# A change to a kernel

A Trainium2 kernel in raw Bass. Each change is traced through the code before it is run; then its result is given, and at the end why.

## The inputs

From the reference program:

~~~python
kernel_name = 'mk_adaln_ffn_d2_seqx_r8_3b3c16'
~~~

The reference program's inputs, by name, type and shape:

~~~text
x: float32 [32, 32, 256]
itok_B_0_7: int32 [32]
L0_cond_weights: float32 [8, 32, 32]
L0_ffn_Wr: float32 [8, 256]
L0_ffn_Wg: float32 [8, 176, 256]
L0_ffn_Wu: float32 [8, 176, 256]
L0_ffn_Wd: float32 [8, 256, 176]
L1_cond_Wg: float32 [256, 1024]
L1_cond_Wu: float32 [256, 1024]
L1_cond_Wd: float32 [1024, 256]
L1_cond_Ag: float32 [8, 256, 16]
L1_cond_Bg: float32 [8, 16, 1024]
L1_cond_Au: float32 [8, 256, 16]
L1_cond_Bu: float32 [8, 16, 1024]
L1_cond_Ad: float32 [8, 1024, 16]
L1_cond_Bd: float32 [8, 16, 256]
L1_ffn_router_w: float32 [16, 256]
L1_ffn_w_gate: float32 [16, 256, 176]
L1_ffn_w_up: float32 [16, 256, 176]
L1_ffn_w_down: float32 [16, 176, 256]
L1_ffn_sh_gate: float32 [256, 704]
L1_ffn_sh_up: float32 [256, 704]
L1_ffn_sh_down: float32 [704, 256]
L1_ffn_sh_gate_w: float32 [256, 1]
~~~

## The kernel

This version passes the check below. Parts that the changes do not touch are left out, as marked.

~~~python
from contextlib import ExitStack
import numpy as np
import concourse.bass as bass
from concourse import mybir
F32 = mybir.dt.float32
F32R = mybir.dt.float32r
BF16 = mybir.dt.bfloat16
I32 = mybir.dt.int32
U32 = mybir.dt.uint32
ALU = mybir.AluOpType
ACT = mybir.ActivationFunctionType
AX_X = mybir.AxisListType.X
P = 128
H = 256
KH = H // P
B, S = 32, 32
N = B * S
NT = N // P
HALF = N // 2
BG = P // S
SUBJ = 8
RANK = 16
I_EXP = 176
GRP = 16
GPE = I_EXP // GRP
E0, K0 = 8, 2
CAP = max(1, int(1.25 * (N * 2 / E0)))
E1, K1 = 16, 4
I_SH = 704
LOGIT1 = E1 + 2
I_COND = 1024
L0, COND, SH = 0, 1, 2
STAGES = (L0, COND, SH)
NC = {L0: E0 * I_EXP // P, COND: I_COND // P, SH: -(-I_SH // P)}
C0 = {st: sum(NC[o] for o in STAGES if o < st) for st in STAGES}
SLOT_TILES = N * K1 // P + E1 - 1
RING = 4
AHEAD = RING + 2
HALF_I = I_EXP // 2
GU_N = 2 * I_EXP
SLOT_COLS = SLOT_TILES + SLOT_TILES % 2
VALUES = 3
ROUTE_N = VALUES * SLOT_COLS
KIN = {st: KH + (st == COND) for st in STAGES}
MOUT = {st: KH + (st == COND) for st in STAGES}
WIDTH = {st: (2 * KIN[st] + MOUT[st]) * P for st in STAGES}
WMAX = max(WIDTH.values())
SH_TAIL = I_SH - (NC[SH] - 1) * P
assert 2 * SH_TAIL == P
SM_A = 0
SM_BD = SM_A + KH * 2 * P
SM_SPLIT = SM_BD + H
SM_R0 = 0
SM_R1 = SM_R0 + KH * E0
R_N = SM_R1 + KH * LOGIT1
WD_CUTS = (0, NT * ROUTE_N // (2 * H), -(-NT * (2 * ROUTE_N + SLOT_COLS) // (2 * H)), E1)
WD_EXPERTS = ((WD_CUTS[2], WD_CUTS[3]), (WD_CUTS[0], WD_CUTS[1]), (WD_CUTS[1], WD_CUTS[2]))
CS_ID, CS_TRI, CS_N = 0, P, 2 * P
CI_IOTA, CI_BLK, CI_AD = 0, E1, E1 + BG
CI_N = CI_AD + 4
CT_LT, CT_THR = 0, E1 * E1
CT_ROW = CT_THR + NT
CT_TILE = CT_ROW + P
CT_TOK = CT_TILE + SLOT_COLS
CT_N = CT_TOK + NT
W1_PIECES = NC[COND]
W1_EXP = E1 // W1_PIECES
SPLIT_EXP = 2
W1_SPLITS = E1 // SPLIT_EXP
def build(nc, d):
    with ExitStack() as ctx:
        def sb(name, shape, dt=F32):
            return ctx.enter_context(nc.sbuf_tensor(name, shape, dt))
        def sem(name):
            return ctx.enter_context(nc.semaphore(name))
        cst = sb("cst", [P, CS_N])
        cst0 = sb("cst0", [P, CI_N])
# ... lines 78 to 81 left out
        cst1 = sb("cst1", [P, CT_N])
        def sb_under(name, shape, dt):
            with nc.sbuf_tensor(name, shape, dt) as store:
                return store
        w1_raw = sb_under("w1_raw", [P, E1 * GU_N], F32)
        w1_lo = sb("w1_lo", [P, E1 * GU_N], F32R)
        w1_gu1 = sb("w1_gu1", [P, E1 * GU_N])
        oh_val_store = sb_under("oh_val_store", [P, 2 * NT * ROUTE_N], F32R)
        w1_dn = sb("w1_dn", [P, E1 * 2 * H])
        def carve(store, sizes):
            at, parts_of = 0, []
            for n in sizes:
                parts_of.append(store[:, at:at + n])
                at += n
            return parts_of
        comb_b0, comb_b1, combT, small = carve(w1_raw, [N, N, N, SM_SPLIT])
        wsel8, wblk, *prod = carve(w1_gu1, [NT * S * SUBJ, NT * P] + [HALF] * 4)
        wsel8 = wsel8.rearrange("p (t d j) -> p t d j", t=NT, d=S)
        wblk = wblk.rearrange("p (t b d) -> p t b d", t=NT, b=BG)
        comb_b = [comb_b0, comb_b1]
        x_tok, la = carve(w1_dn[:, WD_CUTS[2] * 2 * H:], [NT * H, 2 * N])
        _, oh_tile = carve(w1_dn, [2 * NT * ROUTE_N, NT * SLOT_COLS])
        x_tok = x_tok.rearrange("p (t h) -> p t h", t=NT)
        zeros = la
        la = la.rearrange("p (j n) -> p j n", j=2)
# ... lines 107 to 109 left out
        routers = sb("routers", [P, R_N])
        wsub = sb("wsub", [P, SUBJ, S])
        xT = sb("xT", [P, KH, N])
# ... lines 113 to 117 left out
        idx_t = sb("idx_t", [P, NT])
# ... lines 119 to 125 left out
        r_sum = sb("r_sum", [P, NT])
        r_rec = sb("r_rec", [P, NT])
        r_gate = sb("r_gate", [P, NT, E1])
        r_top = sb("r_top", [P, NT, 8])
        r_idx = sb("r_idx", [P, NT, 8], U32)
        r_idf = sb("r_idf", [P, NT, 8])
        r_oh = sb("r_oh", [P, K1, NT, E1])
        r_ohb = sb("r_ohb", [P, K0, NT, E0], BF16)
        r_kept = sb("r_kept", [P, K1, NT, E1])
        comb = sb("comb", [P, NT, E0])
        sg = sb("sg", [P, NT])
        sgT = sb("sgT", [NT, P])
        sg_b = sb("sg_b", [P, N])
        multi = sb("multi", [P, NT, E1], BF16)
        r_cmp = sb("r_cmp", [P, E1, E1])
        r_thr = sb("r_thr", [P, E1, NT])
        tiles = sb("tiles", [P, E1])
        ahead = sb("ahead", [P, E1])
        upto = sb("upto", [P, E1])
        first = sb("first", [P, E1])
# ... lines 146 to 183 left out
        def bank(name):
            return ctx.enter_context(nc.psum_tensor(name, [P, 512], F32))
        Y = [[bank(f"y{m}{s}") for s in range(2)] for m in range(KH)]
        GU = [[bank(f"gu{s}{j}") for j in range(2)] for s in range(2)]
        HA = GU[1]
        logit_ps, rank_ps, combT_ps = GU[1][0], Y[0][1], Y[1]
        ROUTE, turn_ps = GU[1]
        at = np.cumsum([0, NT * LOGIT1, NT * E1, E1, ROUTE_N])
        logit1_ps, rank1_ps, count_ps, slot_ps = (ROUTE[:, a:b] for a, b in zip(at[:-1].tolist(), at[1:].tolist()))
        xgT_ps = [GU[1][1][:, i * H:(i + 1) * H] for i in range(2)]
        gu_ps = [GU[0][i][:, 0:GU_N] for i in range(2)]
        hidT_ps = [GU[1][0][0:HALF_I, i * H:(i + 1) * H] for i in range(2)]
        out_ps = [Y[0][i][:, 0:H] for i in range(2)]
        s_in = {k: sem("in_" + k) for k in ("cst", "idx", "small", "wsub", "xtok0", "xtok1", "xT", "cst0", "cst1", "routers", "idx_t")}
        s_raw = [sem(f"raw_landed{i}") for i in range(2)]
        s_comb = [sem(f"comb_landed{i}") for i in range(2)]
        s_scr = sem("scratch_written")
        s_zero, s_yb = sem("zeros_ready"), sem("y_b_zeroed")
        s_w1, s_w1d = sem("w1_gate_up_landed"), sem("w1_down_landed")
        s_w1h, s_w1l = sem("w1_hi_ready"), sem("w1_lo_ready")
        s_x2t, s_x2c, s_x2 = sem("x2_turned"), sem("x2_in_sbuf"), sem("x2_in_dram")
        s_ohs, s_slot, s_ids = sem("slot_onehots"), sem("slots_done"), sem("ids_ready")
        s_sgp, s_sgt = sem("sg_turned"), sem("sg_turned_sbuf")
# ... lines 207 to 223 left out
        s_hh, s_hl = sem("hid_hi_done"), sem("hid_lo_done")
        s_chain = sem("dve_chain")
        s_soh, s_ws8 = sem("subjects_ready"), sem("half_selected")
        s_blk, s_xc = sem("wblk_ready"), sem("cond0_done")
        s_x1 = sem("x1_ready")
        s_actf, s_acth, s_actl = sem("act_f_ready"), sem("act_hi_ready"), sem("act_lo_ready")
        s_cb16 = sem("consts_ready")
        s_logit, s_lgc, s_rlg, s_exp = sem("logits_done"), sem("logits_read"), sem("shifted_ready"), sem("exp_done")
        s_oh, s_rank = sem("onehot_ready"), sem("rank_done")
        s_cmb, s_cmbT, s_cmbS = sem("comb_ready"), sem("combT_done"), sem("combT_in_sbuf")
        s_la, s_lam, s_lah, s_lal = sem("lora_done"), sem("lora_masked"), sem("lora_hi"), sem("lora_lo")
        s_bd, s_ha = sem("cond_done"), sem("lora_down_done")
        s_own = sem("experts_compared")
        s_gated, s_res = sem("shared_gated"), sem("residual_out")
        block = ctx.enter_context(nc.Block())
        def half(s):
            return slice(s * HALF, (s + 1) * HALF)
        COMB0 = [16 * len({r // I_EXP for r in range(c * P, (c + 1) * P)}) for c in range(2)]
        def pair(st, n, s):
            return GU[s if st == L0 or isinstance(n, int) and n == 2 * C0[COND] + 1 else 0]
        def run_tiles(eng, step):
            body = (SLOT_TILES - RING - AHEAD) // RING
            for i in range(RING):
                step(i, i)
            with eng.Fori(0, body) as r:
                for j in range(RING):
                    step(RING + j + RING * r, j)
            for i in range(RING + RING * body, SLOT_TILES):
                step(i, i % RING)
        def gu_cols(st):
            return slice(0, 2 * KIN[st] * P)
        def split_cols(q):
            return slice(q * SPLIT_EXP * GU_N, (q + 1) * SPLIT_EXP * GU_N)
        def dn_cols(st):
            return slice(2 * KIN[st] * P, WIDTH[st])
        def select_subject(eng, t):
            dim = [P, t.stop - t.start, S, SUBJ]
            return eng.tensor_tensor(wsel8[:, t], wsub[:].rearrange("p s d -> p d s").unsqueeze(1).broadcast_to(dim),
                                     subj_oh[:, t].unsqueeze(2).broadcast_to(dim), ALU.mult)
        def rows(tail):
            return slice(SH_TAIL if tail else 0, P)
        def tile(i):
            return bass.ds(i, 1)
        def isa(i, lo):
            return not isinstance(i, int) or i >= lo
        def below(i, hi):
            return not isinstance(i, int) or i < hi
        def run_chunks(eng, st, first, last, chunk):
            pairs = (last - first) // 2
            if pairs > 1:
                with eng.Fori(0, pairs) as i:
                    for k in range(2):
                        chunk(C0[st] + first + k + 2 * i, (C0[st] + first + k) % 2)
                first += 2 * pairs
            for c in range(first, last):
                chunk(C0[st] + c, (C0[st] + c) % 2)
        def wait_pos(eng, s, v):
            if not isinstance(v, int) or v > 0:
                eng.wait_ge(s, v)
        @block.sync
        def _(sp):
            sp.dma_start(idx_ti[:], d["idx_t"]).then_inc(s_in["idx_t"], 16)
            sp.dma_start(cst0[:], d["cst0"]).then_inc(s_in["cst0"], 16)
            sp.dma_start(wsub[:], d["wsub"]).then_inc(s_in["wsub"], 16)
            sp.dma_start(x_tok[:, 0:NT // 2], d["x_tok"][:, 0:NT // 2]).then_inc(s_in["xtok0"], 16)
            sp.dma_start(x_tok[:, NT // 2:], d["x_tok"][:, NT // 2:]).then_inc(s_in["xtok1"], 16)
            def raw(st, c, par):
                wait_pos(sp, s_w, c - 1)
                sp.dma_start(w_raw[par][:, 0:WIDTH[st]], d["w"][st][bass.ds(c - C0[st], 1)]
                             .rearrange("a p n -> (a p) n")).then_inc(s_raw[par], 16)
            def raw_first(st):
                for c in range(C0[st], C0[st] + 2):
                    raw(st, c, c % 2)
            def combs(st, c, par):
                wait_pos(sp, s_h, 2 * c - 2)
                sp.dma_start(comb_b[par][:],
                             d["scr"][bass.ds((c - C0[st]) * (P // GRP), P // GRP)]
                             .unsqueeze(1).broadcast_to([P // GRP, GRP, N])).then_inc(s_comb[par], 16)
            raw_first(L0)
            sp.dma_start(idx_i[:], d["idx"].broadcast_to([P, B])).then_inc(s_in["idx"], 16)
            sp.dma_start(cst[:], d["cst"]).then_inc(s_in["cst"], 16)
            sp.dma_start(routers[:], d["routers"]).then_inc(s_in["routers"], 16)
            sp.dma_start(small, d["small"]).then_inc(s_in["small"], 16)
            for c in range(2, 4):
                raw(L0, c, c % 2)
            sp.dma_start(xT[:], d["xT"]).then_inc(s_in["xT"], 16)
            sp.wait_ge(s_cmbS, 1)
            for c in range(2):
                for e in range(E0):
                    a, b = (min(max(r - c * P, 0), P) for r in (e * I_EXP, (e + 1) * I_EXP))
                    if a < b:
                        sp.dma_start(comb_b[c][a:b], combT[e:e + 1, :].unsqueeze(1).broadcast_to([1, b - a, N])
                                     ).then_inc(s_comb[c], 16)
            sp.dma_start(d["scr"].rearrange("(e g) n -> e g n", g=GPE),
                         combT[0:E0, :].unsqueeze(1).broadcast_to([E0, GPE, N])).then_inc(s_scr, 16)
            sp.wait_ge(s_scr, 16)
            def l0_chunk(c, par):
                combs(L0, c, par)
                raw(L0, c + 2, par)
            run_chunks(sp, L0, 2, NC[L0] - 2, l0_chunk)
            for c in range(NC[L0] - 2, NC[L0]):
                combs(L0, c, c % 2)
            sp.dma_start(cst1[:], d["cst1"]).then_inc(s_in["cst1"], 16)
            sp.wait_ge(s_zero, 1)
            sp.dma_start(d["y_b"].rearrange("(p t) h -> p (t h)", p=P), zeros).then_inc(s_yb, 16)
            raw_first(COND)
            sp.wait_ge(s_h, 2 * NC[L0])
            def w1_piece(k):
                n = W1_EXP * GU_N
                for j, w in enumerate((w1_raw, w1_gu1)):
                    sp.dma_start(w[:, bass.ds(k * n, n)], d["w1_gu"][:, bass.ds(j * E1 * GU_N + k * n, n)]
                                 ).then_inc(s_w1, 16)
            def cond_chunk(c, par):
                raw(COND, c, par)
                w1_piece(c - C0[COND])
# ... lines 339 to 349 left out
            def w1_dn_piece(k):
                w = slice(*(e * 2 * H for e in WD_EXPERTS[k]))
                sp.dma_start(w1_dn[0:HALF_I, w], d["w1_dn"][:, w]).then_inc(s_w1d, 16)
            w1_dn_piece(0)
            sp.wait_ge(s_sgt, 1)
# ... lines 355 to 372 left out
        def _(pool):
            nc.gpsimd.memset(zeros, 0.0).then_inc(s_zero, 1)
            pool.wait_ge(s_in["wsub"], 16)
            pool.wait_ge(s_soh, 1)
            select_subject(nc.gpsimd, slice(NT // 2, NT)).then_inc(s_ws8, 1)
            def low(st, c, par):
                for rounded, split, w in ((s_whi, s_wg, gu_cols(st)), (s_whd, s_w, dn_cols(st))):
                    pool.wait_ge(rounded, c + 1)
                    nc.gpsimd.tensor_tensor(w_lo[par][:, w], w_raw[par][:, w], w_hi[par][:, w].bitcast(F32),
                                            ALU.subtract).then_inc(split, 1)
            low(L0, 0, 0)
            low(L0, 1, 1)
# ... lines 385 to 391 left out
            def w1_low(q):
                pool.wait_ge(s_w1h, q + 1)
                w = split_cols(q)
                nc.gpsimd.tensor_tensor(w1_lo[:, w], w1_raw[:, w], w1_hi[:, w].bitcast(F32),
                                        ALU.subtract).then_inc(s_w1l, 1)
# ... lines 397 to 401 left out
            def hold(sem_of, v):
                pool.wait_ge(sem_of, v)
                pool.sem_inc(s_held, 1)
            def gather(i, j):
                hold(t_get, i + 1)
                nc.gpsimd.indirect_dma_start(xg[j], None, d["x2"], bass.IndirectOffsetOnAxis(ap=get[j][:], axis=0)
                                             ).then_inc(t_in[j], 16)
# ... lines 409 to 419 left out
            def step(i, j):
                scatter(i, j)
                if below(i, SLOT_TILES - AHEAD):
                    gather(i + AHEAD, (j + AHEAD) % RING)
# ... lines 424 to 434 left out
        def _(act):
            A = nc.scalar
            def round_gate_up(st, c, par):
                act.wait_ge(s_raw[par], 8 * (c - par) + 16)
                wait_pos(act, s_d if st == COND else s_u, 2 * c - 2)
                w = gu_cols(st)
                A.activation(w_hi[par][:, w], w_raw[par][:, w], ACT.Copy).then_inc(s_whi, 1)
            def round_down(st, c, par):
                wait_pos(act, s_d, 2 * c - 2)
                w = dn_cols(st)
                A.activation(w_hi[par][:, w], w_raw[par][:, w], ACT.Copy).then_inc(s_whd, 1)
            def round_weights(st, c, par):
                round_gate_up(st, c, par)
                round_down(st, c, par)
            def silu_of(st, n, s, tail=False):
                act.wait_ge(*((s_u, n + 1) if tail else (s_g, n + 1)))
                wait_pos(act, s_prod, n - 1)
                gate = pair(st, n, s)[s if tail else 0][0:SH_TAIL if tail else P]
                A.activation(silu[s][rows(tail)], gate, ACT.Silu).then_inc(s_silu, 1)
            def hid_high(st, n, s, tail=False):
                if st == L0:
                    act.wait_ge(s_h, n + 1)
                else:
                    act.wait_ge(s_prod, n + 1)
                wait_pos(act, s_d, n - 1)
                A.activation(hid_hi[s][rows(tail)], hid[s][rows(tail)], ACT.Copy).then_inc(s_hh, 1)
            def chunk_of(st, nxt=None):
                def chunk(c, par):
# ... lines 463 to 467 left out
                return chunk
            def units(st, first):
                run_chunks(act, st, first, NC[st] - 1, chunk_of(st))
                c = C0[st] + NC[st] - 1
                chunk_of(st, st + 1)(c, c % 2)
            round_weights(L0, 0, 0)
            round_weights(L0, 1, 1)
            for s in range(2):
                act.wait_ge(s_xc, s + 1)
                for m in range(KH):
                    A.activation(act_f[:, m, half(s)], Y[m][s][:], ACT.Copy).then_inc(s_actf, 1)
            for s in range(2):
                for m in range(KH):
                    act.wait_ge(s_actf, s * KH + m + 1)
                    A.activation(act_hi[:, m, half(s)], act_f[:, m, half(s)], ACT.Copy).then_inc(s_acth, 1)
            act.wait_ge(s_rlg, 1)
            A.activation(r_ex[:, :, 0:E0], r_lg[:, :, 0:E0], ACT.Exp).then_inc(s_exp, 1)
            for n in range(4):
                silu_of(L0, n, n % 2)
                if n == 2:
                    round_gate_up(L0, 2, 0)
            for n in range(4):
                hid_high(L0, n, n % 2)
            round_down(L0, 2, 0)
            units(L0, 2)
            for s in range(2):
                for m in range(KH):
                    act.wait_ge(s_x1, s * KH + m + 1)
                    A.activation(act_hi[:, m, half(s)], xT[:, m, half(s)], ACT.Copy).then_inc(s_acth, 1)
            for s in range(2):
                for j in range(2):
                    act.wait_ge(s_lam, 2 * s + j + 1)
                    A.activation(la_hi[:, j, half(s)], la[:, j, half(s)], ACT.Copy).then_inc(s_lah, 1)
            chunk_of(COND)(C0[COND], C0[COND] % 2)
            units(COND, 1)
            for s in range(2):
                act.wait_ge(s_lam, 4 + s + 1)
                A.activation(la_hi[:, 0, half(s)], la[:, 0, half(s)], ACT.Copy).then_inc(s_lah, 1)
            for s in range(2):
                act.wait_ge(s_bd, s + 1)
                for m in range(KH):
                    A.activation(act_hi[:, m, half(s)], Y[m][s][:], ACT.Copy).then_inc(s_acth, 1)
            for s in range(2):
                for m in range(KH):
                    act.wait_ge(s_actl, 4 * KH + s * KH + m + 1)
                    A.activation(act_f[:, m, half(s)], Y[m][s][:], ACT.Copy).then_inc(s_actf, 1)
            c = C0[SH]
            def turned(b):
                act.wait_ge(s_x2t, b + 1)
                A.activation(x_tok[:, 2 * b:2 * b + 2].rearrange("p t h -> p (t h)"), turn_ps[:],
                             ACT.Copy).then_inc(s_x2c, 1)
            def turned_in(i, par):
                act.wait_ge(t_xT, i + 1)
                if isa(i, 2):
                    act.wait_ge(t_gu, i - 1)
                A.activation(xgT_hi[par][:], xgT_ps[par][:, 0:P], ACT.Copy).then_inc(t_xh, 1)
                A.activation(xgT_1[par][:], xgT_ps[par][:, P:2 * P], ACT.Copy).then_inc(t_xTs, 1)
            def w1_high(q):
                if q == 0:
                    act.wait_ge(s_w1, 16 * KH * W1_PIECES)
                w = split_cols(q)
                A.activation(w1_hi[:, w], w1_raw[:, w], ACT.Copy).then_inc(s_w1h, 1)
            for n in range(2 * NC[SH]):
                s, k = n % 2, c + n // 2
# ... lines 532 to 538 left out
                if n == 0:
                    act.wait_ge(s_rlg, 2)
                    A.activation(r_ex[:], r_lg[:], ACT.Exp).then_inc(s_exp, 1)
                elif n <= 4:
                    turned(n - 1)
                elif n == 5:
                    act.wait_ge(s_sgp, 1)
                    A.activation(sgT[:], turn_ps[0:NT, 0:P], ACT.Copy).then_inc(s_sgt, 1)
                if 1 <= n <= W1_SPLITS:
                    w1_high(n - 1)
            def step(i, j):
                par = j % 2
                act.wait_ge(t_gu, i + 1)
                if isa(i, 2):
                    act.wait_ge(t_hd, i - 1)
                A.activation(t_silu[par], gu_ps[par][:, 0:I_EXP], ACT.Silu).then_inc(t_act, 1)
                if below(i, SLOT_TILES - 1):
                    turned_in(i + 1, 1 - par)
                if isinstance(i, int) and 1 <= i < 3:
                    act.wait_ge(s_bt, i)
                    for b in range(2):
                        t = (i - 1) * NT // 2 + 2 * b
                        A.activation(base[:, t:t + 2].rearrange("p t h -> p (t h)"), Y[b][i - 1][:],
                                     ACT.Copy).then_inc(s_bc, 1)
            run_tiles(act, step)
        @block.vector
        def _(dve):
            count = [0]
            def chain(ins):
                count[0] += 1
                ins.then_inc(s_chain, 1)
                dve.wait_ge(s_chain, count[0])
            V = nc.vector
            blkm = cst0[:, CI_BLK:CI_BLK + BG]
            dve.wait_ge(s_in["idx_t"], 16)
            chain(V.tensor_copy(idx_t[:], idx_ti[:]))
            dve.wait_ge(s_in["cst0"], 16)
            V.tensor_tensor(subj_oh[:], cst0[:, CI_IOTA:CI_IOTA + SUBJ].unsqueeze(1).broadcast_to([P, NT, SUBJ]),
                            idx_t[:].unsqueeze(2).broadcast_to([P, NT, SUBJ]), ALU.is_equal).then_inc(s_soh, 1)
            dve.wait_ge(s_soh, 1)
            dve.wait_ge(s_in["wsub"], 16)
            for q in range(4):
                t = slice(q * NT // 4, (q + 1) * NT // 4)
# ... lines 582 to 586 left out
                dim = [P, NT // 4, BG, S]
                V.tensor_tensor(wblk[:, t], wsel[:, t].unsqueeze(2).broadcast_to(dim),
                                blkm.unsqueeze(1).unsqueeze(3).broadcast_to(dim), ALU.mult).then_inc(s_blk, 1)
            dve.wait_ge(s_in["idx"], 16)
            chain(V.tensor_copy(idx_f[:], idx_i[:]))
            V.tensor_scalar(lmask[:], idx_f[:], cst0[:, CI_AD:CI_AD + 1], None, ALU.is_equal).then_inc(s_cb16, 1)
            dve.wait_ge(s_in["cst"], 16)
            V.tensor_copy(tri[:], cst[:, CS_TRI:CS_TRI + P]).then_inc(s_cb16, 1)
            V.memset(ones[:], 1.0).then_inc(s_cb16, 1)
            def act_low(base, src):
                for s in range(2):
                    for m in range(KH):
                        dve.wait_ge(s_acth, base + s * KH + m + 1)
                        V.tensor_tensor(act_lo[:, m, half(s)], src(m, s), act_hi[:, m, half(s)].bitcast(F32),
                                        ALU.subtract).then_inc(s_actl, 1)
            def shift(lg, ne):
                chain(V.reduce_max(r_max[:], lg, axis=AX_X))
                return V.tensor_tensor(r_lg[:, :, 0:ne], lg, r_max[:].unsqueeze(2).broadcast_to([P, NT, ne]),
                                       ALU.subtract)
            def softmax(ne, j):
                dve.wait_ge(s_exp, j)
                chain(V.reduce_sum(r_sum[:], r_ex[:, :, 0:ne], axis=AX_X))
                chain(V.reciprocal(r_rec[:], r_sum[:]))
                chain(V.tensor_tensor(r_gate[:, :, 0:ne], r_ex[:, :, 0:ne],
                                      r_rec[:].unsqueeze(2).broadcast_to([P, NT, ne]), ALU.mult))
# ... lines 612 to 619 left out
                chain(ins)
                chain(V.tensor_copy(r_idf[:], r_idx[:]))
            def onehot(out, ne, k):
                iota = cst0[:, CI_IOTA:CI_IOTA + ne].unsqueeze(1).broadcast_to([P, NT, ne])
                return V.tensor_tensor(out[:, k, :, 0:ne], iota,
                                       r_idf[:, :, k].unsqueeze(2).broadcast_to([P, NT, ne]), ALU.is_equal)
            def comb_out():
                for s in range(2):
                    dve.wait_ge(s_cmbT, s + 1)
                    ins = V.tensor_copy(combT[0:E0, half(s)], combT_ps[s][0:E0, :])
                ins.then_inc(s_cmbS, 1)
            def product(st, n, s, out, tail=False):
                dve.wait_ge(s_u, n + 1)
                dve.wait_ge(s_silu, n + 1)
                up = pair(st, n, s)[s if tail else 1]
                V.tensor_tensor(out[rows(tail)], silu[s][rows(tail)], up[rows(tail)], ALU.mult).then_inc(s_prod, 1)
            def weigh(st, c, par, s, src):
                dve.wait_ge(s_prod, 2 * c + s + 1)
                dve.wait_ge(s_comb[par], 8 * (c - par) + COMB0[par])
                V.tensor_tensor(hid[s][:], src[:], comb_b[par][:, half(s)], ALU.mult).then_inc(s_h, 1)
            def hid_low(n, s, tail=False):
                dve.wait_ge(s_hh, n + 1)
                wait_pos(dve, s_d, n - 1)
                V.tensor_tensor(hid_lo[s][rows(tail)], hid[s][rows(tail)], hid_hi[s][rows(tail)].bitcast(F32),
                                ALU.subtract).then_inc(s_hl, 1)
            def unit(st, c, par, s, tail=False):
                n = 2 * c + s
                product(st, n, s, prod[s] if st == L0 else hid[s], tail)
                if st == L0:
                    weigh(st, c, par, s, prod[s])
                hid_low(n, s, tail)
            def units(st, first):
                run_chunks(dve, st, first, NC[st], lambda c, par: [unit(st, c, par, s) for s in range(2)])
            act_low(0, lambda m, s: act_f[:, m, half(s)])
            dve.wait_ge(s_logit, 1)
            shift(logit_ps[:, 0:NT * E0].rearrange("p (t e) -> p t e", t=NT), E0).then_inc(s_rlg, 1)
            softmax(E0, 1)
            top(E0)
            onehot(r_ohb, E0, 0)
            onehot(r_ohb, E0, 1).then_inc(s_oh, 1)
            product(L0, 0, 0, prod[0])
            dve.wait_ge(s_oh, 1)
            dve.wait_ge(s_rank, 1)
            rank = rank_ps[:, 0:K0 * NT * E0].rearrange("p (k t e) -> p k t e", k=K0, t=NT)
            for k in range(K0):
                ins = V.scalar_tensor_tensor(out=r_kept[:, k, :, 0:E0], in0=rank[:, k], scalar=float(CAP),
                                             in1=r_ohb[:, k], op0=ALU.is_le, op1=ALU.mult)
            chain(ins)
            for k in range(K0):
                ins = V.tensor_tensor(r_oh[:, k, :, 0:E0], r_kept[:, k, :, 0:E0],
                                      r_top[:, :, k].unsqueeze(2).broadcast_to([P, NT, E0]), ALU.mult)
            chain(ins)
            V.tensor_tensor(comb[:, :, 0:E0], r_oh[:, 0, :, 0:E0], r_oh[:, 1, :, 0:E0], ALU.add).then_inc(s_cmb, 1)
            comb_out()
            product(L0, 1, 1, prod[1])
            product(L0, 2, 0, prod[2])
            for s in range(2):
                weigh(L0, 0, 0, s, prod[s])
            for s in range(2):
                hid_low(s, s)
            product(L0, 3, 1, prod[3])
            dve.wait_ge(s_hl, 2)
            for s in range(2):
                weigh(L0, 1, 1, s, prod[2 + s])
            for s in range(2):
                hid_low(2 + s, s)
            units(L0, 2)
            dve.wait_ge(s_in["xT"], 16)
            for s in range(2):
                dve.wait_ge(s_d, 2 * C0[COND] - 1 + s)
                for m in range(KH):
                    V.tensor_tensor(xT[:, m, half(s)], xT[:, m, half(s)], Y[m][s][:], ALU.add).then_inc(s_x1, 1)
                for m in range(KH):
                    dve.wait_ge(s_acth, 4 + s * KH + m + 1)
                    V.tensor_tensor(act_lo[:, m, half(s)], xT[:, m, half(s)], act_hi[:, m, half(s)].bitcast(F32),
                                    ALU.subtract).then_inc(s_actl, 1)
            dve.wait_ge(s_yb, 16)
            dve.wait_ge(s_cb16, 3)
            def keep_adapter(j, s, ps):
                mask = lmask[:, s * B // 2:(s + 1) * B // 2].unsqueeze(2).broadcast_to([P, B // 2, S])
                V.tensor_tensor(la[:, j, half(s)].rearrange("p (b t) -> p b t", t=S),
                                ps[:].rearrange("p (b t) -> p b t", t=S), mask, ALU.mult).then_inc(s_lam, 1)
            def lora_low(j, s, done):
                dve.wait_ge(s_lah, done)
                V.tensor_tensor(la_lo[:, j, half(s)], la[:, j, half(s)], la_hi[:, j, half(s)].bitcast(F32),
                                ALU.subtract).then_inc(s_lal, 1)
            for s in range(2):
                for j in range(2):
# ... lines 708 to 734 left out
            chain(V.tensor_tensor(r_kept[:, 1], r_oh[:, 2], r_oh[:, 3], ALU.add))
            V.tensor_tensor(multi[:], r_kept[:, 0], r_kept[:, 1], ALU.add).then_inc(s_oh, 1)
            V.tensor_scalar(r_max[:], r_ex[:, :, E1], 1.0, None, ALU.add)
            chain(V.tensor_scalar(r_sum[:], r_sum[:], 1e-9, None, ALU.max))
            V.reciprocal(sg[:], r_max[:]).then_inc(s_cmb, 1)
            chain(V.reciprocal(r_rec[:], r_sum[:]))
            chain(V.tensor_tensor(r_top[:, :, 0:K1], r_top[:, :, 0:K1],
# ... lines 742 to 776 left out
            def slot_rows(k):
                if k >= 2:
                    dve.wait_ge(s_slot, k - 1)
                V.tensor_tensor(oh_row[k % 2], cst1[:, CT_ROW:CT_ROW + P].unsqueeze(1).broadcast_to([P, NT, P]),
                                row_k[:, k].unsqueeze(2).broadcast_to([P, NT, P]), ALU.is_equal)
# ... lines 782 to 800 left out
            def tokens(i, j):
                if isa(i, RING):
                    dve.wait_ge(t_xT, i - RING + 1)
                V.tensor_scalar(get[j][:], get_f[:, tile(i)], 1.0, None, ALU.mult).then_inc(t_get, 1)
# ... lines 805 to 813 left out
            def turned_low(i, par):
                dve.wait_ge(t_xTs, i + 1)
                V.tensor_tensor(xgT_lo[par][:], xgT_ps[par][:, 0:P], xgT_hi[par][:].bitcast(F32),
                                ALU.subtract).then_inc(t_xl, 1)
# ... lines 818 to 825 left out
            def gate_shared(s):
                dve.wait_ge(s_sgb, 16)
                dve.wait_ge(s_d, 2 * (C0[SH] + NC[SH]) - 1 + s)
                for m in range(KH):
                    V.tensor_tensor(gated[s][:, m], Y[m][s][:], sg_b[:, half(s)], ALU.mult).then_inc(s_gated, 1)
            def add_x1(s):
                dve.wait_ge(s_gated, KH * (s + 1))
                for m in range(KH):
                    V.tensor_tensor(xT[:, m, half(s)], xT[:, m, half(s)], gated[s][:, m], ALU.add).then_inc(s_res, 1)
            gate_shared(0)
            def hidden(i, par):
                dve.wait_ge(t_act, i + 1)
                if isa(i, 2):
                    dve.wait_ge(t_hT, i - 1)
                V.tensor_tensor(t_hid[par], t_silu[par], gu_ps[par][:, I_EXP:GU_N], ALU.mult).then_inc(t_hd, 1)
# ... lines 841 to 846 left out
            def turned_hidden(i, par):
                dve.wait_ge(t_hT, SLOT_TILES if not below(i, SLOT_TILES - 2) else i + 1)
                if isa(i, 2):
                    dve.wait_ge(t_dn, i - 1)
                V.tensor_copy(t_hidT[par][:].rearrange("p k n -> p (k n)"), hidT_ps[par]).then_inc(t_hTs, 1)
# ... lines 852 to 871 left out
        def _(pe):
            T = nc.tensor
            def mm3(out, w, x, start, stop):
                T.matmul(out, w[0], x[0], start=start, stop=False)
                T.matmul(out, w[0], x[1], start=False, stop=False)
                return T.matmul(out, w[1], x[0], start=False, stop=stop)
            def parts(t, *ix):
                return tuple(a[ix] for a in t)
            ACTV, SMALL, LA = (act_hi, act_lo), (small_hi, small_lo), (la_hi, la_lo)
            A = slice(None)
            for s in range(2):
                pe.wait_ge(s_in[f"xtok{s}"], 16)
                for t in range(s * NT // 2, (s + 1) * NT // 2):
                    pe.wait_ge(s_blk, t // 2 + 1)
# ... lines 886 to 889 left out
            def logits(ps, done, off, ne):
                pe.wait_ge(s_in["routers"], 16)
                for t in range(NT):
                    if t % 4 == 0:
                        pe.wait_ge(s_actf, done + (t // 4 + 1) * KH)
                    for k in range(KH):
                        last = T.matmul(ps[:, t * ne:(t + 1) * ne], act_f[:, k, t * P:(t + 1) * P],
                                        routers[:, off + k * ne:off + (k + 1) * ne], start=k == 0, stop=k == KH - 1)
                last.then_inc(s_logit, 1)
            eye = cst[:, CS_ID:CS_ID + P]
            def comb_transposed():
                pe.wait_ge(s_cmb, 1)
                for t in range(NT):
                    ins = T.transpose(combT_ps[t // 4][0:E0, (t % 4) * P:(t % 4 + 1) * P], comb[:, t], eye)
                    if t % 4 == 3:
                        ins.then_inc(s_cmbT, 1)
            def ranks():
                pe.wait_ge(s_cb16, 3)
                pe.wait_ge(s_oh, 1)
                oh = r_ohb[:].rearrange("p k t e -> p (k t e)")
                total = K0 * NT * E0
                T.matmul(rank_ps[:, 0:total], tri[:], oh, start=True, stop=False)
                for b in range(1, K0 * NT):
                    last = T.matmul(rank_ps[:, b * E0:total], ones[:], oh[:, 0:total - b * E0], start=False,
                                    stop=b == K0 * NT - 1)
                last.then_inc(s_rank, 1)
            def gate_up(st, c, par, s, lora=False, between=None, tail=False):
                n, K = 2 * c + s, KIN[st]
                back = 2 if st == L0 or tail and s == 1 else 1
                if s == 0:
                    pe.wait_ge(s_wg, c + 1)
                if not (lora and s == 1):
                    wait_pos(pe, s_silu, n + 1 - back)
                    wait_pos(pe, s_prod, n + 1 - back)
                if tail:
                    for k in range(K):
                        last = mm3(GU[0][s][:], parts((w_hi[par], w_lo[par]), A, slice(k * P, (k + 1) * P)),
                                   parts(ACTV, A, k, half(s)), k == 0, k == K - 1)
                    last.then_inc(s_u, 1)
                    return
                for j, done in ((0, s_g), (1, s_u)):
                    if j and between:
                        between()
                    for k in range(K):
                        if k == KH and lora:
                            pe.wait_ge(s_lal, 2 * s + j + 1)
                        x = parts(ACTV, A, k, half(s)) if k < KH else parts(LA, A, j, half(s))
                        off = (j * K + k) * P
                        last = mm3(pair(st, n, s)[j][:], parts((w_hi[par], w_lo[par]), A, slice(off, off + P)),
                                   x, k == 0, k == K - 1)
                    last.then_inc(done, 1)
            def down(st, c, par, s, start=False, stop=False, tail=False):
                n = 2 * c + s
                if s == 0:
                    pe.wait_ge(s_w, c + 1)
                pe.wait_ge(s_hh, n + 1)
                pe.wait_ge(s_hl, n + 1)
                order = (KH, 0, 1) if stop and st == COND else range(MOUT[st])
                for m in order:
                    if start and m == KH:
                        pe.wait_ge(s_prod, 2 * C0[COND] + 2)
                    off = (2 * KIN[st] + m) * P
                    closed = stop and (st != COND or m == KH)
                    last = mm3((Y[m][s] if m < KH else HA[s])[:], parts((w_hi[par], w_lo[par]), rows(tail), slice(off, off + P)),
                               parts((hid_hi[s], hid_lo[s]), rows(tail)), start, closed)
                    if stop and m == KH:
                        last.then_inc(s_ha, 1)
                last.then_inc(s_d, 1)
            def middle(st, c, par, start=False, stop=False):
                gate_up(st, c, par, 0)
                down(st, c - 1, 1 - par, 1, start=start)
                gate_up(st, c, par, 1)
                down(st, c, par, 0, stop=stop)
# ... lines 963 to 972 left out
            logits(logit_ps, 0, SM_R0, E0)
            pe.wait_ge(s_actl, KH)
            gate_up(L0, 0, 0, 0)
            pe.wait_ge(s_actl, 2 * KH)
            pe.wait_ge(s_rlg, 1)
            gate_up(L0, 0, 0, 1, between=ranks)
            comb_transposed()
            gate_up(L0, 1, 1, 0)
            gate_up(L0, 1, 1, 1)
            gate_up(L0, 2, 0, 0)
            pe.wait_ge(s_cmbS, 1)
            for c in range(2):
                for s in range(2):
                    down(L0, c, c, s, start=c == 0)
            gate_up(L0, 2, 0, 1)
            down(L0, 2, 0, 0)
            run_chunks(pe, L0, 3, NC[L0] - 1, lambda c, par: middle(L0, c, par))
            finish(L0)
            pe.wait_ge(s_small, 2)
            for s in range(2):
# ... lines 993 to 1024 left out
            def turn_gate():
                pe.wait_ge(s_cmb, 2)
                pe.wait_ge(s_x2c, 4)
                T.transpose(turn_ps[0:NT, 0:P], sg[:], eye).then_inc(s_sgp, 1)
            def slots(k):
                pe.wait_ge(s_ohs, k + 1)
# ... lines 1031 to 1107 left out
            def expert(i):
                return pe.value_load(own[0:1, tile(i)], min_val=0, max_val=E1 - 1)
# ... lines 1110 to 1147 left out
            def hold(e):
                for reg, v in zip(held, e):
                    pe.reg_mov(reg, v)
            def take():
                return [pe.snap(reg, min_val=0, max_val=E1 - 1) for reg in held]
# ... lines 1153 to 1167 left out
def chunks(gate, up, down):
    k, i = gate.shape
    n = i // P
    def cols(w):
        return w.reshape(k // P, P, n, P).transpose(2, 1, 0, 3).reshape(n, P, k)
    return np.ascontiguousarray(np.concatenate([cols(gate), cols(up), down.reshape(n, P, -1)], axis=2))
def on_partitions(w):
    return w.reshape(KH, P, -1).transpose(1, 0, 2)
def kernel(**inputs):
# ... lines 1177 to 1194 left out
    w1_gu = np.concatenate([a["L1_ffn_w_gate"], a["L1_ffn_w_up"]], axis=2)
    w1_gu = w1_gu.reshape(E1, KH, P, GU_N).transpose(2, 1, 0, 3).reshape(P, -1)
    w1_dn = a["L1_ffn_w_down"].reshape(E1, 2, HALF_I, H).transpose(2, 0, 1, 3).reshape(HALF_I, -1)
    la = np.stack([on_partitions(flat(a["L1_cond_Ag"])), on_partitions(flat(a["L1_cond_Au"]))], axis=2)
    small = np.concatenate([
        la.reshape(P, -1), lo_b(a["L1_cond_Bd"])], axis=1)
    routers = np.concatenate([
        on_partitions(a["L0_ffn_Wr"].T).reshape(P, -1),
        on_partitions(np.concatenate([a["L1_ffn_router_w"].T, a["L1_ffn_sh_gate_w"], np.zeros((H, 1), np.float32)],
                                     axis=1)).reshape(P, -1)], axis=1)
    cst = np.zeros((P, CS_N), np.float32)
    cst[:, CS_ID:CS_ID + P] = np.eye(P)
    cst[:, CS_TRI:CS_TRI + P] = np.triu(np.ones((P, P)))
    cst0 = np.zeros((P, CI_N), np.float32)
    cst0[:, CI_IOTA:CI_IOTA + E1] = np.arange(E1)
    cst0[np.arange(P), CI_BLK + np.arange(P) // S] = 1
    cst0[:, CI_AD] = np.arange(P) // RANK
    cst1 = np.zeros((P, CT_N), np.float32)
    cst1[:, CT_LT:CT_LT + E1 * E1] = np.tril(np.ones((E1, E1)), -1).reshape(-1)
    cst1[:, CT_THR:CT_THR + NT] = P * np.arange(NT)
    cst1[:, CT_ROW:CT_ROW + P] = np.arange(P)
    cst1[:, CT_TILE:CT_TILE + SLOT_COLS] = np.arange(SLOT_COLS)
    cst1[:, CT_TOK:CT_TOK + NT] = np.arange(N).reshape(NT, P).T + 1
    arrays = {
        "cst0": cst0, "cst1": cst1, "w1_gu": w1_gu, "w1_dn": w1_dn, "cst": cst, "idx": a["itok_B_0_7"].reshape(1, B),
        "idx_t": np.repeat(a["itok_B_0_7"].reshape(NT, BG), S, axis=1).T, "small": small, "routers": routers,
        "wsub": np.tile(a["L0_cond_weights"].transpose(1, 0, 2), (BG, 1, 1)),
        "x_tok": x.reshape(NT, P, H).transpose(1, 0, 2), "xT": on_partitions(x.T), "w0": w0, "wc": wc,
        "ws": ws,
    }
    arrays = {k: np.ascontiguousarray(v) for k, v in arrays.items()}
    nc = bacc.Bacc("TRN2", target_bir_lowering=False, num_devices=1)
    d = {k: nc.dram_tensor("in_" + k, v.shape, mybir.dt.from_np(v.dtype), kind="ExternalInput").ap()
         for k, v in arrays.items()}
    d["w"] = {L0: d["w0"], COND: d["wc"], SH: d["ws"]}
    d["scr"] = nc.dram_tensor("scr", (E0 * GPE, N), F32, kind="Internal").ap()
    d["sg"] = nc.dram_tensor("sg_tok", (N,), F32, kind="Internal").ap()
    d["x2"] = nc.dram_tensor("x2", (N, H), F32, kind="Internal").ap()
    d["y_b"] = nc.dram_tensor("y_b", (N, H), F32, kind="Internal").ap()
    d["out"] = nc.dram_tensor("out", (N, H), F32, kind="ExternalOutput").ap()
    build(nc, d)
    r = run(nc, [{"in_" + k: v for k, v in arrays.items()}], core_ids=[0])
    return r.results[0]["out"].reshape(B, S, H)
~~~

## The check

Each version is built for the chip and then run in the instruction-level simulator with its race detector on. The run must end, and the outputs must be finite and agree with the reference within bounds. A version can fail by a data race, a semaphore race, a deadlock, NaN or inf, wrong values, a read of memory that it has not written, or a refusal by the build. The simulator fills memory that was never written with NaN and refuses most reads of bytes that still belong to an earlier tile.

## Change 1, to the kernel above

~~~diff
--- before.py
+++ after.py
@@ -21,8 +21,6 @@
 SUBJ = 8
 RANK = 16
 I_EXP = 176
-GRP = 16
-GPE = I_EXP // GRP
 E0, K0 = 8, 2
 CAP = max(1, int(1.25 * (N * 2 / E0)))
 E1, K1 = 16, 4
@@ -56,6 +54,8 @@
 WD_CUTS = (0, NT * ROUTE_N // (2 * H), -(-NT * (2 * ROUTE_N + SLOT_COLS) // (2 * H)), E1)
 WD_EXPERTS = ((WD_CUTS[2], WD_CUTS[3]), (WD_CUTS[0], WD_CUTS[1]), (WD_CUTS[1], WD_CUTS[2]))
 CS_ID, CS_TRI, CS_N = 0, P, 2 * P
+CB_F, CB_HI, CB_LO, CB_N = 0, E0, 2 * E0, 3 * E0
+SPREAD = 2
 CI_IOTA, CI_BLK, CI_AD = 0, E1, E1 + BG
 CI_N = CI_AD + 4
 CT_LT, CT_THR = 0, E1 * E1
@@ -94,7 +94,8 @@
                 parts_of.append(store[:, at:at + n])
                 at += n
             return parts_of
-        comb_b0, comb_b1, combT, small = carve(w1_raw, [N, N, N, SM_SPLIT])
+        comb_b0, comb_b1, combT, small, sel_raw = carve(w1_raw, [N, N, N, SM_SPLIT, SPREAD * P])
+        _, sel, combT_r = carve(w1_lo, [3 * N + SM_SPLIT + SPREAD * P, SPREAD * P, N])
         wsel8, wblk, *prod = carve(w1_gu1, [NT * S * SUBJ, NT * P] + [HALF] * 4)
         wsel8 = wsel8.rearrange("p (t d j) -> p t d j", t=NT, d=S)
         wblk = wblk.rearrange("p (t b d) -> p t b d", t=NT, b=BG)
@@ -132,7 +133,7 @@
         r_oh = sb("r_oh", [P, K1, NT, E1])
         r_ohb = sb("r_ohb", [P, K0, NT, E0], BF16)
         r_kept = sb("r_kept", [P, K1, NT, E1])
-        comb = sb("comb", [P, NT, E0])
+        comb = sb("comb", [P, NT, CB_N])
         sg = sb("sg", [P, NT])
         sgT = sb("sgT", [NT, P])
         sg_b = sb("sg_b", [P, N])
@@ -194,7 +195,7 @@
         gu_ps = [GU[0][i][:, 0:GU_N] for i in range(2)]
         hidT_ps = [GU[1][0][0:HALF_I, i * H:(i + 1) * H] for i in range(2)]
         out_ps = [Y[0][i][:, 0:H] for i in range(2)]
-        s_in = {k: sem("in_" + k) for k in ("cst", "idx", "small", "wsub", "xtok0", "xtok1", "xT", "cst0", "cst1", "routers", "idx_t")}
+        s_in = {k: sem("in_" + k) for k in ("cst", "idx", "small", "wsub", "xtok0", "xtok1", "xT", "cst0", "cst1", "routers", "idx_t", "sel")}
         s_raw = [sem(f"raw_landed{i}") for i in range(2)]
         s_comb = [sem(f"comb_landed{i}") for i in range(2)]
         s_scr = sem("scratch_written")
@@ -230,7 +231,8 @@
         s_cb16 = sem("consts_ready")
         s_logit, s_lgc, s_rlg, s_exp = sem("logits_done"), sem("logits_read"), sem("shifted_ready"), sem("exp_done")
         s_oh, s_rank = sem("onehot_ready"), sem("rank_done")
-        s_cmb, s_cmbT, s_cmbS = sem("comb_ready"), sem("combT_done"), sem("combT_in_sbuf")
+        s_cmb, s_cmbT, s_cmbS = sem("comb_ready"), sem("combT_done"), sem("combT_split_in_sbuf")
+        s_cmbF, s_sel, s_sprd, s_sprS = sem("combT_in_sbuf"), sem("sel_ready"), sem("comb_spread"), sem("comb_spread_sbuf")
         s_la, s_lam, s_lah, s_lal = sem("lora_done"), sem("lora_masked"), sem("lora_hi"), sem("lora_lo")
         s_bd, s_ha = sem("cond_done"), sem("lora_down_done")
         s_own = sem("experts_compared")
@@ -238,7 +240,10 @@
         block = ctx.enter_context(nc.Block())
         def half(s):
             return slice(s * HALF, (s + 1) * HALF)
-        COMB0 = [16 * len({r // I_EXP for r in range(c * P, (c + 1) * P)}) for c in range(2)]
+        def comb_rows(c):
+            first, last = c * P // I_EXP, ((c + 1) * P - 1) // I_EXP
+            cut = P // 2 if first == last else last * I_EXP - c * P
+            return ((first, 0, cut), (last, cut, P))
         def pair(st, n, s):
             return GU[s if st == L0 or isinstance(n, int) and n == 2 * C0[COND] + 1 else 0]
         def run_tiles(eng, step):
@@ -296,31 +301,26 @@
                     raw(st, c, c % 2)
             def combs(st, c, par):
                 wait_pos(sp, s_h, 2 * c - 2)
-                sp.dma_start(comb_b[par][:],
-                             d["scr"][bass.ds((c - C0[st]) * (P // GRP), P // GRP)]
-                             .unsqueeze(1).broadcast_to([P // GRP, GRP, N])).then_inc(s_comb[par], 16)
+                for e, a, b in comb_rows(c):
+                    sp.dma_start(comb_b[par][a:b], d["scr"][e:e + 1, :].unsqueeze(1).broadcast_to([1, b - a, N])
+                                 ).then_inc(s_comb[par], 16)
             raw_first(L0)
             sp.dma_start(idx_i[:], d["idx"].broadcast_to([P, B])).then_inc(s_in["idx"], 16)
             sp.dma_start(cst[:], d["cst"]).then_inc(s_in["cst"], 16)
             sp.dma_start(routers[:], d["routers"]).then_inc(s_in["routers"], 16)
+            sp.dma_start(sel_raw[0:CB_N], d["sel"]).then_inc(s_in["sel"], 16)
             sp.dma_start(small, d["small"]).then_inc(s_in["small"], 16)
             for c in range(2, 4):
                 raw(L0, c, c % 2)
             sp.dma_start(xT[:], d["xT"]).then_inc(s_in["xT"], 16)
-            sp.wait_ge(s_cmbS, 1)
-            for c in range(2):
-                for e in range(E0):
-                    a, b = (min(max(r - c * P, 0), P) for r in (e * I_EXP, (e + 1) * I_EXP))
-                    if a < b:
-                        sp.dma_start(comb_b[c][a:b], combT[e:e + 1, :].unsqueeze(1).broadcast_to([1, b - a, N])
-                                     ).then_inc(s_comb[c], 16)
-            sp.dma_start(d["scr"].rearrange("(e g) n -> e g n", g=GPE),
-                         combT[0:E0, :].unsqueeze(1).broadcast_to([E0, GPE, N])).then_inc(s_scr, 16)
+            sp.wait_ge(s_cmbF, 2)
+            sp.dma_start(d["scr"], combT[0:E0, :]).then_inc(s_scr, 16)
             sp.wait_ge(s_scr, 16)
             def l0_chunk(c, par):
                 combs(L0, c, par)
                 raw(L0, c + 2, par)
-            run_chunks(sp, L0, 2, NC[L0] - 2, l0_chunk)
+            for c in range(2, NC[L0] - 2):
+                l0_chunk(c, c % 2)
             for c in range(NC[L0] - 2, NC[L0]):
                 combs(L0, c, c % 2)
             sp.dma_start(cst1[:], d["cst1"]).then_inc(s_in["cst1"], 16)
@@ -484,8 +484,16 @@
             A.activation(r_ex[:, :, 0:E0], r_lg[:, :, 0:E0], ACT.Exp).then_inc(s_exp, 1)
             for n in range(4):
                 silu_of(L0, n, n % 2)
+                if n == 1:
+                    for s in range(2):
+                        act.wait_ge(s_cmbT, s + 1)
+                        A.activation(combT[0:E0, half(s)], combT_ps[s][0:E0, :], ACT.Copy).then_inc(s_cmbF, 1)
                 if n == 2:
                     round_gate_up(L0, 2, 0)
+            for c in range(SPREAD):
+                for s in range(2):
+                    act.wait_ge(s_sprd, 2 * c + s + 1)
+                    A.activation(comb_b[c][:, half(s)], Y[c][s][:], ACT.Copy).then_inc(s_sprS, 1)
             for n in range(4):
                 hid_high(L0, n, n % 2)
             round_down(L0, 2, 0)
@@ -593,6 +601,8 @@
             dve.wait_ge(s_in["cst"], 16)
             V.tensor_copy(tri[:], cst[:, CS_TRI:CS_TRI + P]).then_inc(s_cb16, 1)
             V.memset(ones[:], 1.0).then_inc(s_cb16, 1)
+            dve.wait_ge(s_in["sel"], 16)
+            V.tensor_copy(sel[0:CB_N], sel_raw[0:CB_N]).then_inc(s_sel, 1)
             def act_low(base, src):
                 for s in range(2):
                     for m in range(KH):
@@ -626,8 +636,7 @@
             def comb_out():
                 for s in range(2):
                     dve.wait_ge(s_cmbT, s + 1)
-                    ins = V.tensor_copy(combT[0:E0, half(s)], combT_ps[s][0:E0, :])
-                ins.then_inc(s_cmbS, 1)
+                    V.tensor_copy(combT_r[0:CB_N, half(s)], combT_ps[s][0:CB_N, :]).then_inc(s_cmbS, 1)
             def product(st, n, s, out, tail=False):
                 dve.wait_ge(s_u, n + 1)
                 dve.wait_ge(s_silu, n + 1)
@@ -635,7 +644,10 @@
                 V.tensor_tensor(out[rows(tail)], silu[s][rows(tail)], up[rows(tail)], ALU.mult).then_inc(s_prod, 1)
             def weigh(st, c, par, s, src):
                 dve.wait_ge(s_prod, 2 * c + s + 1)
-                dve.wait_ge(s_comb[par], 8 * (c - par) + COMB0[par])
+                if isinstance(c, int) and c < SPREAD:
+                    dve.wait_ge(s_sprS, 2 * c + s + 1)
+                else:
+                    dve.wait_ge(s_comb[par], 16 * (c - par))
                 V.tensor_tensor(hid[s][:], src[:], comb_b[par][:, half(s)], ALU.mult).then_inc(s_h, 1)
             def hid_low(n, s, tail=False):
                 dve.wait_ge(s_hh, n + 1)
@@ -669,15 +681,18 @@
                 ins = V.tensor_tensor(r_oh[:, k, :, 0:E0], r_kept[:, k, :, 0:E0],
                                       r_top[:, :, k].unsqueeze(2).broadcast_to([P, NT, E0]), ALU.mult)
             chain(ins)
-            V.tensor_tensor(comb[:, :, 0:E0], r_oh[:, 0, :, 0:E0], r_oh[:, 1, :, 0:E0], ALU.add).then_inc(s_cmb, 1)
+            f, hi, lo = (comb[:, :, at:at + E0] for at in (CB_F, CB_HI, CB_LO))
+            chain(V.tensor_tensor(f, r_oh[:, 0, :, 0:E0], r_oh[:, 1, :, 0:E0], ALU.add))
+            chain(V.tensor_copy(hi.bitcast(F32R), f))
+            V.tensor_tensor(lo, f, hi, ALU.subtract).then_inc(s_cmb, 1)
             comb_out()
             product(L0, 1, 1, prod[1])
             product(L0, 2, 0, prod[2])
+            product(L0, 3, 1, prod[3])
             for s in range(2):
                 weigh(L0, 0, 0, s, prod[s])
             for s in range(2):
                 hid_low(s, s)
-            product(L0, 3, 1, prod[3])
             dve.wait_ge(s_hl, 2)
             for s in range(2):
                 weigh(L0, 1, 1, s, prod[2 + s])
@@ -900,9 +915,18 @@
             def comb_transposed():
                 pe.wait_ge(s_cmb, 1)
                 for t in range(NT):
-                    ins = T.transpose(combT_ps[t // 4][0:E0, (t % 4) * P:(t % 4 + 1) * P], comb[:, t], eye)
+                    ins = T.transpose(combT_ps[t // 4][0:CB_N, (t % 4) * P:(t % 4 + 1) * P], comb[:, t], eye)
                     if t % 4 == 3:
                         ins.then_inc(s_cmbT, 1)
+            def comb_spread():
+                pe.wait_ge(s_sel, 1)
+                for c in range(SPREAD):
+                    for s in range(2):
+                        pe.wait_ge(s_cmbS, s + 1)
+                        if c == 1:
+                            pe.wait_ge(s_cmbF, s + 1)
+                        T.matmul(Y[c][s][:], sel[0:CB_N, c * P:(c + 1) * P], combT_r[0:CB_N, half(s)], start=True,
+                                 stop=True).then_inc(s_sprd, 1)
             def ranks():
                 pe.wait_ge(s_cb16, 3)
                 pe.wait_ge(s_oh, 1)
@@ -979,8 +1003,9 @@
             comb_transposed()
             gate_up(L0, 1, 1, 0)
             gate_up(L0, 1, 1, 1)
+            comb_spread()
             gate_up(L0, 2, 0, 0)
-            pe.wait_ge(s_cmbS, 1)
+            pe.wait_ge(s_sprS, 2 * SPREAD)
             for c in range(2):
                 for s in range(2):
                     down(L0, c, c, s, start=c == 0)
@@ -1215,8 +1240,11 @@
     cst1[:, CT_ROW:CT_ROW + P] = np.arange(P)
     cst1[:, CT_TILE:CT_TILE + SLOT_COLS] = np.arange(SLOT_COLS)
     cst1[:, CT_TOK:CT_TOK + NT] = np.arange(N).reshape(NT, P).T + 1
+    sel = np.zeros((CB_N, SPREAD * P), np.float32)
+    for r in range(SPREAD * P):
+        sel[[CB_HI + r // I_EXP, CB_LO + r // I_EXP], r] = 1
     arrays = {
-        "cst0": cst0, "cst1": cst1, "w1_gu": w1_gu, "w1_dn": w1_dn, "cst": cst, "idx": a["itok_B_0_7"].reshape(1, B),
+        "sel": sel, "cst0": cst0, "cst1": cst1, "w1_gu": w1_gu, "w1_dn": w1_dn, "cst": cst, "idx": a["itok_B_0_7"].reshape(1, B),
         "idx_t": np.repeat(a["itok_B_0_7"].reshape(NT, BG), S, axis=1).T, "small": small, "routers": routers,
         "wsub": np.tile(a["L0_cond_weights"].transpose(1, 0, 2), (BG, 1, 1)),
         "x_tok": x.reshape(NT, P, H).transpose(1, 0, 2), "xT": on_partitions(x.T), "w0": w0, "wc": wc,
@@ -1227,7 +1255,7 @@
     d = {k: nc.dram_tensor("in_" + k, v.shape, mybir.dt.from_np(v.dtype), kind="ExternalInput").ap()
          for k, v in arrays.items()}
     d["w"] = {L0: d["w0"], COND: d["wc"], SH: d["ws"]}
-    d["scr"] = nc.dram_tensor("scr", (E0 * GPE, N), F32, kind="Internal").ap()
+    d["scr"] = nc.dram_tensor("scr", (E0, N), F32, kind="Internal").ap()
     d["sg"] = nc.dram_tensor("sg_tok", (N,), F32, kind="Internal").ap()
     d["x2"] = nc.dram_tensor("x2", (N, H), F32, kind="Internal").ap()
     d["y_b"] = nc.dram_tensor("y_b", (N, H), F32, kind="Internal").ap()
~~~

### Trace

1. Hunks in order:
   - `GRP`, `GPE` removed; `CB_F/HI/LO/N` = 0, 8, 16, 24 and `SPREAD = 2` added.
   - `w1_raw` carve gains `sel_raw`; `w1_lo` carve gains `sel` and `combT_r`.
   - `comb` widens to 24 columns per tile.
   - New semaphores: `in_sel`, `s_cmbF`, `s_sel`, `s_sprd`, `s_sprS`.
   - `COMB0` gives way to `comb_rows`.
   - SP: `combs` sends two row-range DMAs, `scr` is written once, `l0_chunk` becomes a Python loop.
   - ACT: copies `combT_ps` (Y[1]) to `combT`, then Y[c][s] to `comb_b[c]`.
   - DVE: casts `sel`, writes `combT_r` from `combT_ps`, new waits in `weigh`, splits `comb`, moves `product(L0, 3, ...)`.
   - PE: transposes 24 columns; `comb_spread` writes all four Y banks; waits `s_sprS` 4.
   - Host: `sel` array, `scr` shape (8, 1024).

2. Carves. `w1_raw` has 16*352 = 5632 columns. N+N+N+SM_SPLIT = 3072+768 = 3840, and `sel_raw` takes 3840..4096. `sb_under` releases its store, so `w1_lo`, allocated next with the same size, is laid out over `w1_raw`. Its skipped part is 4096 columns; `sel` is 4096..4352 and `combT_r` 4352..5376, inside 5632 and clear of the five `w1_raw` pieces. Later, `w1_piece` overwrites these bytes behind `sp.wait_ge(s_h, 2 * NC[L0])`. The `s_h` increments follow `s_sprS`, which follows `s_sprd`, the last read of `sel` and `combT_r`. Ordered. The added `comb` space is 512 bytes per partition; the total cannot be formed.

3. `comb_rows`, NC[L0] = 11. c=2: rows 256..383, experts 1 and 2, cut 352-256 = 96. c=3: expert 2 twice, cut 64. c=6: experts 4 and 5, cut 880-768 = 112. c=10: rows 1280..1407, expert 7 twice, cut 64. All 128 rows are covered each time. `c // I_EXP` arithmetic and slices need integers: the loop `range(2, NC[L0] - 2)` gives 2..8 and the next gives 9 and 10.

4. `s_comb` counts. Each `combs` adds 32. `weigh` waits `16 * (c - par)`: c=2 wants 32, c=3 wants 32 on the other semaphore, c=10 wants 160 = 5*32. Can c+2's DMAs fill c's count? `wait_pos(sp, s_h, 2 * c - 2)` holds them until both weighs of c-2 finished, so every wait asks for all increments issued so far. The same wait protects `comb_b[0]` at c=2: it requires `s_h` 2, after both readers of ACT's copy.

5. `scr`. `sp.wait_ge(s_cmbF, 2)` precedes the write from `combT[0:E0, :]`; `s_scr` 16 precedes the reads. Rows 0..7 of the transpose are `f`, the unsplit values, so later chunks use the right data.

6. Numbers. `hi` is written as float32r, `lo = f - hi`, each step chained. `combT_r` rows 8..15 and 16..23 are selected by `sel[[CB_HI + r // I_EXP, CB_LO + r // I_EXP], r] = 1`, so the matmul over 24 partitions gives hi+lo. Rows 0..7 get zero weights and are finite. For r up to 255 the expert is 0 or 1. Values close to `f` result.

7. Could the new waits deadlock? DVE: product 0, ranks, `comb`, `comb_out`, products 1, 2, 3, then weigh. ACT: silu 0, silu 1, the `s_cmbT` copies, silu 2, `round_gate_up(L0, 2, 0)`, silu 3, spread copies, `hid_high`. PE: `comb_transposed`, `gate_up(1,1,0)` needs `s_silu` 1 and `s_prod` 1; `gate_up(1,1,1)` needs 2 and 2. DVE reaches product 1 after `comb_out`, which needs only the transposes. ACT's silu 3 needs `s_prod` 2. `comb_spread` needs `s_cmbS` 2 and `s_cmbF` 2, both earlier. `gate_up(2,0,0)` needs `s_silu` 3 and `s_prod` 3, which DVE delivers before any `weigh`. `hid_high(2)` needs `s_h` 3 and `s_d` 1, from PE's downs after `s_sprS` 4. `weigh(1,...)` waits `s_hl` 2, which needs `s_hh` 2. No cycle shows in the printed lines.

8. PSUM writes by `comb_spread`. Y[0][0]: last read by ACT for `act_f`, covered by the `s_actf` waits in `logits`. Y[0][1]: `rank_ps`, read by DVE before `s_cmb`, and `s_cmbS` is later. Y[1][s]: `combT_ps`, read by DVE (`s_cmbS`) and ACT (`s_cmbF`); for c=1 PE waits on both at s+1. `down(..., start=True)` overwrites Y after `pe.wait_ge(s_sprS, 2 * SPREAD)`. PE against readers is ordered.

9. Readers against each other. DVE: `dve.wait_ge(s_cmbT, s + 1)` then `V.tensor_copy(combT_r[0:CB_N, half(s)], combT_ps[s][0:CB_N, :])`. ACT: `act.wait_ge(s_cmbT, s + 1)` then `A.activation(combT[0:E0, half(s)], combT_ps[s][0:E0, :], ACT.Copy)`. Both read bank Y[1][s], partitions 0..23 and 0..7, both quadrant 0. Is one held for the other? ACT waits only for `s_cmbT`; DVE waits only for `s_cmbT`; `s_cmbF` and `s_cmbS` are waited on by SP and PE only. Nothing orders the two.

10. Do they actually meet? PE signals `s_g` 2 before `ranks` and `s_u` 2 before `comb_transposed`. ACT's silu 1 needs `s_g` 2, so it can be parked at `s_cmbT` 1 well before the transposes, which also wait for the DVE chain ending in `s_cmb`. DVE goes from that chain straight to `comb_out`. Both engines are released by the same increment and each streams 512 columns of one bank. The overlap at s=0 is nearly certain.

11. Does read against read count? The Trainium skill's PSUM page says two different engines on the same bank and quadrant at once raise `PSUM_COLLISION`, ScalarE read with VectorE read included, with wrong data for colliding readers. The unchanged kernel separates such readers elsewhere: `turned_low` waits `t_xTs`, ACT's second read of the bank, though its data needs only `t_xh`; and ACT waits `s_actl` at 4*KH + s*KH + m + 1 before rereading Y[m][s], though the copy into `act_f` takes nothing from `act_lo`. Before the change only DVE read `combT_ps`, so the pair is new.

12. The spread copies: ACT alone reads Y[c][s]; DVE meanwhile reads GU banks in `product`. PE then writes GU[0] in `gate_up(2,0,0)` after `s_prod` 3. No second pair there. Lines left out (`chunk`, `top`, `finish`) do not touch this.

13. Weighing: addresses, counts, values and progress close. The one opening is ACT and DVE reading Y[1][0], then Y[1][1], released together by `s_cmbT` with no mutual wait. The forecast is a PSUM bank conflict reported as a race; the remaining doubt is whether the check charges two reads.

Verdict before the run: it fails with a data race (chance of passing: 29 in 100).

### Result

The version failed with a data race.

~~~text
PsumBankConflict: PSUM bank conflict (core 0): Activation READ(y10) and the earlier DVE READ(y10) both use PSUM bank 2, partitions 0-31, and nothing orders them: the earlier instruction is DVE instruction #54 and engine Activation is only synchronized with DVE instructions through #53.
Prior Instruction I-1177 : DVE TensorCopy wait:S[combT_done]>=1 out=[dt.float32r@w1_lo_set+4352:[[5632, 24], [1, 512]]] in=[dt.float32@y10_set:[[512, 24], [1, 512]]]  update:S[combT_split_in_sbuf]++1
Current Instruction I-560 : ACT Activation wait:S[combT_done]>=1 out=[dt.float32@w1_raw_set+2048:[[5632, 8], [1, 512]]] in=[dt.float32@y10_set:[[512, 8], [1, 512]], 0, 1, 0] func=ActivationFunctionType.Copy  update:S[combT_in_sbuf]++1
~~~

## Trying a fix

Steps 9 to 11 found it: Activation's read of `y10` (I-560) and DVE instruction #54 (I-1177) both wait only for `combT_done` 1. Activation must wait for DVE's copy; `s_cmbS` already counts it per half, and `comb_out` needs nothing from Activation's copies.

~~~diff
--- before.py
+++ after.py
@@ -487,5 +487,5 @@
                 if n == 1:
                     for s in range(2):
-                        act.wait_ge(s_cmbT, s + 1)
+                        act.wait_ge(s_cmbS, s + 1)
                         A.activation(combT[0:E0, half(s)], combT_ps[s][0:E0, :], ACT.Copy).then_inc(s_cmbF, 1)
                 if n == 2:
~~~

`s_cmbS` at s+1 follows DVE's read of the same bank, and DVE itself waited for `s_cmbT`, so the transposes stay ordered too. While Activation reads Y[1][0], DVE can only be in Y[1][1]. No cycle arises: `comb_out` comes before `product(L0, 1, ...)` and waits only for PE. No count or space changes. The remaining doubt is a later fault, in the spread copies or left-out lines, that this one hid. Chance of passing: 86 in 100.

The patched version passed the check.

The run confirms that the patch cures the fault; the patched version was not run on a chip. What is given up is starting Activation's copy on the transposes alone: each half now follows DVE's copy of it. The forecast's "DVE can only be in Y[1][1]" is false: DVE may already be in `product(L0, 1, 1, prod[1])`, which reads a `GU` bank. The printed lines show no other place to mend.

## Why change 1 failed

The rule comes from the message and from the Trainium skill's PSUM page: two engines on one bank and one 32-partition quadrant must be ordered, reads against reads included. Before the change, DVE alone read `combT_ps` in the printed lines.

A run on a chip would be harmed if the reads overlap: that page measured `PSUM_COLLISION` and mostly wrong data for ScalarE-read with VectorE-read. The overlap itself was not run on a chip.

The trace in hindsight. The forecast was right. Step 9 decided it, with "Nothing orders the two"; the message names its s=0 case. Step 3 misquotes the code: its "`c // I_EXP` arithmetic" is `c * P // I_EXP`; the cuts 96, 64, 112 and 64 recount correctly. Step 2's offset 4352 for `combT_r` agrees with the message. Step 13's doubt whether two reads are charged is settled: they are. Step 10's "nearly certain" overlap is not settled, since the message reports missing order rather than timing. Step 12's remark that `chunk`, `top` and `finish` "do not touch this" rests on left-out lines. Step 7's finding of no cycle is supported by the patched version passing, with one wait put on another semaphore.

To carry over. When a change adds a second engine on a PSUM bank and quadrant that another engine already reads or writes, check that one access is ordered after the other has completed, by a direct wait or through a chain of waits. A shared wait on the PE producer does not order two readers against each other, and reads by two engines in one bank and quadrant at the same time collide.
